# A change to a kernel

A Trainium2 kernel in raw Bass. Each change is traced through the code before it is run; then its result is given, and at the end why.

## The inputs

The reference program's inputs, by name, type and shape:

~~~text
x: float32 [4096, 128]
adj: float32 [4096, 4096]
L0_gnn_d_list: float32 [3, 4096]
L0_gnn_weight: float32 [128, 128]
L0_gnn_filt: float32 [3, 4096]
L0_gnn_bias: float32 [128]
L1_gnn_t: float32 [1]
L1_gnn_alpha: float32 [1]
L1_gnn_W: float32 [128, 128]
L1_gnn_b: float32 [128]
L2_gnn_W1: float32 [128, 128]
L2_gnn_b1: float32 [128]
L2_gnn_W2: float32 [128, 128]
L2_gnn_b2: float32 [128]
L3_gnn_W: float32 [128, 256]
L3_gnn_b: float32 [128]
~~~

## The kernel

This version passes the check below. Parts that the changes do not touch are left out, as marked.

~~~python
from contextlib import ExitStack
import concourse.bass as bass
from concourse import mybir
F32 = mybir.dt.float32
F16 = mybir.dt.float16
BF16 = mybir.dt.bfloat16
U32 = mybir.dt.uint32
ALU = mybir.AluOpType
ACT = mybir.ActivationFunctionType
AXX = mybir.AxisListType.X
P = 128
CHUNK = 512
TPC = CHUNK // P
KEPT = 7
UNIT = 5
STORES = [(0, 3), (3, 5)]
LAG = 3
X_PARTS = 4
TOP = 4
WIDE = 4
# ... lines 21 to 26 stand in the diff
OPERAND = [0, 1, 0, 1, 1, 0]
def gnn_kernel(nc, x, adj, d_list, w0, filt, bias0, alpha, w1, b1, wz, bz, w2, b2, w3, b3, out):
    N, D = x.shape
    JD = d_list.shape[0]
    KT = N // P
    NCH = N // CHUNK
    NAT_UNITS = KT // TPC
    XT_PART = KT // X_PARTS
    UPC = (KT - KEPT) // UNIT
    assert D == P and UPC * UNIT + KEPT == KT and NCH % 2 == 0
    at_dram = nc.dram_tensor("at_scratch", [NCH, UPC, P, UNIT * 2 * CHUNK], F16).ap()
    x_dram = [None, nc.dram_tensor("x1_scratch", [N, D], F32).ap(), nc.dram_tensor("x2_scratch", [N, D], F32).ap(),
              nc.dram_tensor("x3_scratch", [N, D], F32).ap()]
    x_dram[0] = x
    y_dram = nc.dram_tensor("y_scratch", [N, D], F32).ap()
    res_dram = nc.dram_tensor("res_scratch", [N, D], F32).ap()
    with ExitStack() as ctx:
# ... lines 44 to 47 left out
        def sem(name):
            return ctx.enter_context(nc.semaphore(name))
        kept = sb("kept", [P, NCH, KEPT, 2, CHUNK], F16)
        slot_elems = UNIT * 2 * CHUNK
        nat_elems = TPC * CHUNK * 2
        region = sb("region", [P, 4 * nat_elems + 2 * slot_elems], F16)
        ring = [region[:, s * slot_elems:(s + 1) * slot_elems].rearrange("p (k h n) -> p k h n", k=UNIT, h=2)
# ... lines 55 to 65 left out
        def chunk_buffer(s):
            at = (TILE_SLOTS + s) * tile_elems
# ... lines 68 to 71 left out
        yop = [sb(f"yop{b}", [P, 2, KT, D], F16) for b in range(2)]
# ... lines 73 to 76 left out
        t_nat = sb("t_nat", [P, TPC, D], F32)
# ... lines 78 to 83 left out
        gath = [gath_all[:, t, :, :] for t in range(TPC)]
# ... lines 85 to 117 left out
        S = bias[3][:, :].rearrange("p (t r) -> p t r", r=TOP)
# ... lines 119 to 122 left out
        pt = [ps(f"pt{b}", [P, CHUNK]) for b in range(4)]
# ... lines 124 to 128 left out
        wide = [acc[0][:, :], acc[1][:, :], pnat[:, :, :].rearrange("p t f -> p (t f)"), pxT[:, :]]
# ... lines 130 to 132 left out
        def late_acc(c):
            return wide[c] if c < WIDE else pt[c % 2][:, :]
        par_loaded, late_loaded, consts, ident_made = [sem(f"par_loaded{q}") for q in range(2)], sem("late_loaded"), sem("consts"), sem("ident_made")
        x0_loaded = [sem(f"x0_loaded{q}") for q in range(X_PARTS)]
        y0_ready = sem("y0_ready")
        setup_pe, setup_dve = sem("setup_pe"), sem("setup_dve")
        nat_loaded = [sem(f"nat_loaded{s}") for s in range(4)]
        rows_summed_act, rows_summed_dve = sem("rows_summed_act"), sem("rows_summed_dve")
        tr_done, high_done, low_done = sem("tr_done"), sem("high_done"), sem("low_done")
        stage_used = sem("stage_used")
        stage_stored = [[sem(f"stage_stored{s}_{part}") for part in range(len(STORES))] for s in range(2)]
        unit_loaded = [sem(f"unit_loaded{s}") for s in range(UPC)]
        unit_used = sem("unit_used")
        acc_full, hT_ready, nat_full, nat_read = sem("acc_full"), sem("hT_ready"), sem("nat_full"), sem("nat_read")
        xT_full, xT_ready, zT_read = sem("xT_full"), sem("xT_ready"), sem("zT_read")
        xin_loaded, xin_free, sum_loaded = sem("xin_loaded"), sem("xin_free"), sem("sum_loaded")
        var_ready, std_ready, yop_ready = sem("var_ready"), sem("std_ready"), sem("yop_ready")
        xout_ready, xout_stored = sem("xout_ready"), sem("xout_stored")
        z_ready = sem("z_ready")
        chain_dve, rows_closed = sem("chain_dve"), sem("rows_closed")
        sq_ready, sqT_full, sqT_ready = sem("sq_ready"), sem("sqT_full"), sem("sqT_ready")
        near_full, near_copied, near_used = sem("near_full"), sem("near_copied"), sem("near_used")
        d2_ready, S_ready, deg_ready, root_ready = sem("d2_ready"), sem("S_ready"), sem("deg_ready"), sem("root_ready")
        dinv_ready, yhi_ready, yw_full, yw_ready = sem("dinv_ready"), sem("yhi_ready"), sem("yw_full"), sem("yw_ready")
        x2_loaded = [sem(f"x2_loaded{b}") for b in range(2)]
        y_stored = [sem(f"y_stored{b}") for b in range(2)]
        tile_loaded = [sem(f"tile_loaded{s}") for s in range(TILE_SLOTS)]
        tile_used = sem("tile_used")
        late_loaded_unit = [sem(f"late_loaded_unit{s}") for s in range(UPC)]
        late_used = sem("late_used")
# ... lines 163 to 169 stand in the diff
        ALL = [0, 1, 2, 3, 4, 5]
        XT = [2, 3, 4, 5]
        XTS = [2, 4, 5]
        XIN = [1, 2, 4, 5]
        XINL = [1, 2]
        YOP = [0, 1, 2, "y", 4]
# ... lines 176 to 188 stand in the diff
            with eng.Fori(1, NCH // 2) as pair:
                body(pair * 2, 0, pair)
                body(pair * 2 + 1, 1, pair)
        def first(c):
            return isinstance(c, int) and c == 0
        def rows(t, c):
            return t[bass.ds(c * CHUNK, CHUNK), :].rearrange("(t p) f -> p t f", p=P)
        def per_row(v, c):
            return v[:, bass.ds(c * TPC, TPC)].unsqueeze(2).to_broadcast([P, TPC, D])
        def over_tiles(v):
            return v[:, :].unsqueeze(1).to_broadcast([P, TPC, D])
        PARAM_LOADS = [(t_nat[:, 0, :], w1), (t_nat[:, 1:3, :], w3.rearrange("o (h f) -> o h f", h=2)),
# ... lines 201 to 208 left out
        def _(sp):
            def load_natural(c, par, m):
                for u in range(NAT_UNITS):
                    s = u % 4
                    if not (isinstance(c, int) and c == 0 and u < 4):
                        before = c * NAT_UNITS + (u - 4) + 1
                        sp.wait_ge(tr_done, before * TPC)
                        sp.nop(nofuse=True)
                        half = c * (NAT_UNITS // 2) + (u - 4) // 2 + 1
                        sp.wait_ge(rows_summed_dve if u % 2 == 0 else rows_summed_act, half)
# ... lines 219 to 225 left out
            sp.wait_ge(tr_done, NCH * KT)
            sp.wait_ge(rows_summed_dve, NCH * NAT_UNITS // 2)
            sp.wait_ge(rows_summed_act, NCH * NAT_UNITS // 2)
            sp.wait_ge(acc_full, NCH)
            for s in range(2):
                for part in range(len(STORES)):
                    sp.wait_ge(stage_stored[s][part], 16 * NCH * UPC // 2)
            def stream(p):
                def units(c, par, m):
                    for u in range(UPC):
                        if p > 1 or not isinstance(c, int) or c > 0:
                            if u == UPC - 1:
                                sp.wait_ge(acc_full, p * NCH + c)
                            else:
                                sp.wait_ge(unit_used, ((p - 1) * NCH + c - 1) * (UPC - 1) + u + 1)
                        sp.dma_start(ring[u].rearrange("p k h n -> p (k h n)"),
                                     at_dram[bass.ds(c, 1), u, :, :].rearrange("c p n -> (c p) n")
                                     ).then_inc(unit_loaded[u], 16)
                each_chunk(sp, units)
            stream(1)
# ... lines 246 to 251 stand in the diff
                    n = (kt - KEPT) * WIDE + c
                    if n >= TILE_SLOTS:
                        sp.wait_ge(tile_used, n - TILE_SLOTS + 1)
# ... lines 255 to 272 stand in the diff
            pool.memset(ones3[:, :], 0.0).then_inc(ident_made, 1)
            pool.memset(eps_ln[:, :], 1e-5).then_inc(consts, 1)
            pool.memset(eps_d2[:, :], 1e-10).then_inc(consts, 1)
            pool.memset(gath_all[:, :, :, :], 0.0).then_inc(consts, 1)
            pool.wait_ge(ident_made, 2)
            pool.memset(ones3[0:3, :], 1.0).then_inc(consts, 1)
            pool.affine_select(out=ident[:, :], in_=ident[:, :], compare_op=ALU.not_equal, fill=1.0, base=0,
                               pattern=[[-1, P]], channel_multiplier=1).then_inc(ident_made, 1)
            for dst, src in PARAM_LOADS[1::2]:
                pool.dma_start(dst, src).then_inc(par_loaded[1], 16)
            def store_units(c, par, m):
                for u in range(UPC):
                    s = (par * UPC + u) % 2
                    for part, (k0, k1) in enumerate(STORES):
                        pool.wait_ge(low_done, c * KT + KEPT + u * UNIT + k1)
                        pool.nop(nofuse=True)
                        cols = slice(k0 * 2 * CHUNK, k1 * 2 * CHUNK)
                        pool.dma_start(at_dram[bass.ds(c, 1), u, :, cols].rearrange("c p n -> (c p) n"),
                                       stage_flat[s][:, cols]).then_inc(stage_stored[s][part], 16)
            each_chunk(pool, store_units)
            def load_xin(p, source, c, first):
# ... lines 294 to 296 left out
                pool.dma_start(xin[:, :, :], rows(source, c)).then_inc(xin_loaded, 16)
# ... lines 298 to 304 left out
            for dst, src in [(w2_sb[:, :], w2), (bias[4][:, :], b2.partition_broadcast(P)),
                             (bias[5][:, :], b3.partition_broadcast(P))]:
                pool.dma_start(dst, src).then_inc(late_loaded, 16)
            def load_x2(g):
                pool.dma_start(x2_in[g % 2], rows(x_dram[2], g)).then_inc(x2_loaded[g % 2], 16)
            pool.wait_ge(acc_full, 4 * NCH)
            load_x2(0)
            load_x2(1)
            for g in range(NCH):
                pool.wait_ge(yw_ready, g + 1)
                pool.dma_start(rows(y_dram, g), yw[g % 2]).then_inc(y_stored[g % 2], 16)
                if g + 2 < NCH:
                    pool.wait_ge(yop_ready, nth(YOP, "y", g))
                    pool.wait_ge(xT_full, nth(XT, 4, g))
                    load_x2(g + 2)
            pool.wait_ge(near_used, KT)
            for b in range(2):
                pool.wait_ge(y_stored[b], 16 * NCH // 2)
            for c in range(NCH):
                for t in range(TPC):
                    if c > 0:
                        pool.wait_ge(gath_used, (c - 1) * TPC + t + 1)
                    if c > 0 or t >= 2:
                        before = c * TPC + t - 2
                        pool.wait_ge(gath_loaded[before % TPC], 16 * TOP * (before // TPC + 1))
                    for r in range(TOP):
                        pool.indirect_dma_start(gath[t][:, r, :], None, y_dram,
                                                bass.IndirectOffsetOnAxis(ap=idx8(c * TPC + t)[:, r:r + 1], axis=0)
                                                ).then_inc(gath_loaded[t], 16)
# ... lines 334 to 342 stand in the diff
                act.wait_ge(xT_full, nth(XT, p, c))
                if not (p == 2 and isinstance(c, int) and c == 0):
                    act.wait_ge(nat_full, n - 1)
                    act.wait_ge(hT_ready, n - 1)
                turned = late_turn if p == 5 else pxT
                nc.scalar.activation(xT[:, :], turned[:, :], ACT.Copy,
                                     scale=one_alpha[:, 0:1] if p == 2 else 1.0).then_inc(xT_ready, 1)
            if p in (0, 1, 3, 4, 5):
                act.wait_ge(acc_full, n)
                if not (p == 0 and isinstance(c, int) and c == 0):
                    act.wait_ge(nat_full, n - 1)
                nc.scalar.activation(hT[:, :], late_acc(c) if p >= 4 else acc[par][:, :], ACT.Copy,
                                     scale=1.0 / (A_SCALE * Y_SCALE[p - 1])).then_inc(hT_ready, 1)
            if p in (1, 2, 5):
                act_finish(act, p, c)
        def act_finish(act, p, c):
            act.wait_ge(var_ready, nth(XIN, p, c))
            nc.scalar.activation(std[:, :], mv[:, :, 1], ACT.Sqrt, bias=eps_ln[:, 0:1]).then_inc(std_ready, 1)
            target = {1: x_dram[1], 2: x_dram[2], 4: x_dram[3], 5: out}[p]
            act.wait_ge(xout_ready, nth(XIN, p, c))
            act.nop(nofuse=True)
            act.dma_start(rows(target, c), xout[:, :, :]).then_inc(xout_stored, 16)
        @block.scalar
        def _(act):
            for dst, src in PARAM_LOADS[::2]:
                act.dma_start(dst, src).then_inc(par_loaded[0], 16)
            act.wait_ge(consts, 3)
            def split_high(c, par, m):
                for kt in range(KT):
# ... lines 372 to 375 left out
                    else:
                        u = (kt - KEPT) // UNIT
                        s = (par * UPC + u) % 2
                        if (kt - KEPT) % UNIT == 0 and not (isinstance(c, int) and c * UPC + u < 2):
                            if u == 1:
                                act.wait_ge(acc_full, c)
                            else:
                                act.wait_ge(stage_used, c * (UPC - 1) + u - 1 if u > 1 else c * (UPC - 1))
                        for part, (k0, k1) in enumerate(STORES):
                            if (kt - KEPT) % UNIT == k0 and not (isinstance(c, int) and c * UPC + u < 2):
                                act.wait_ge(stage_stored[s][part], 16 * (m * UPC + (par * UPC + u) // 2))
                        dst = stage[s][:, (kt - KEPT) % UNIT, 0, :]
                    nc.scalar.activation(dst, pt[kt % 4][:, :], ACT.Copy, scale=A_SCALE).then_inc(high_done, 1)
# ... lines 389 to 409 left out
            def third(c, par, m):
                act_epilogue(act, 3, c, par)
                act.wait_ge(sqT_full, c + 1)
                nc.scalar.activation(sqT[0:3, bass.ds(c * CHUNK, CHUNK)], sq_bank(par), ACT.Copy).then_inc(sqT_ready, 1)
            each_chunk(act, third)
            def load_res(c):
                if c >= 2:
                    act.wait_ge(res_stored[c % 2], 16 * (c // 2))
                act.dma_start(res[c % 2], rows(x_dram[2], c)).then_inc(res_loaded[c % 2], 16)
            def store_res(c):
                act.wait_ge(nat_read, nth(ALL, 4, c))
                act.dma_start(rows(res_dram, c), res[c % 2]).then_inc(res_stored[c % 2], 16)
            def load_sum(c):
                act.wait_ge(res_stored[c % 2], 16 * (c // 2 + 1))
                if c > 0:
                    act.wait_ge(xin_free, nth(XIN, 4, c) - 1)
                act.dma_start(xin[:, :, :], rows(res_dram, c)).then_inc(sum_loaded, 16)
# ... lines 427 to 438 left out
            def turned_x2(g):
                act.wait_ge(xT_full, nth(XT, 4, g))
                if g > 0:
                    act.wait_ge(yw_full, g)
                nc.scalar.activation(xT[:, :], late_turn[:, :], ACT.Copy).then_inc(xT_ready, 1)
# ... lines 444 to 451 left out
            def scale_yw(g):
                act.wait_ge(yw_full, g + 1)
                if g >= 2:
                    act.wait_ge(y_stored[g % 2], 16 * (g // 2))
# ... lines 456 to 460 left out
            for i in range(KT + TPC + 1):
                if i < KT:
                    if i >= 2:
                        act.wait_ge(near_used, i - 1)
                    for j in range(NCH):
                        n = i * NCH + j
                        act.wait_ge(near_full, n + 1)
                        nc.scalar.activation(near[i % 2][:, j * CHUNK:(j + 1) * CHUNK], pt[n % NEAR_BANKS][:, :],
                                             ACT.Copy).then_inc(near_copied, 1)
# ... lines 470 to 503 stand in the diff
        @block.vector
        def _(dve):
            count = [0]
            def step(ins):
                count[0] = count[0] + 1
                ins.then_inc(chain_dve, 1)
                dve.wait_ge(chain_dve, count[0])
            steps_of = {}
            start_of = {}
            def counted(kind, c, body):
                if isinstance(c, int) and c == 0:
                    start_of[kind] = count[0]
                else:
                    count[0] = c * steps_of[kind] + start_of[kind]
                before = count[0]
                body()
                if isinstance(c, int) and c == 0:
                    steps_of[kind] = count[0] - before
            def close(kind, chunks=NCH):
                count[0] = start_of[kind] + chunks * steps_of[kind]
            def split(p, src, c):
                buf = yop[OPERAND[p + 1]]
                hi, lo = buf[:, 0, bass.ds(c * TPC, TPC), :], buf[:, 1, bass.ds(c * TPC, TPC), :]
                step(nc.vector.tensor_scalar(hi, src, Y_SCALE[p], None, ALU.mult))
                nc.vector.scalar_tensor_tensor(lo, src, Y_SCALE[p], hi, ALU.mult, ALU.subtract).then_inc(yop_ready, 1)
# ... lines 529 to 545 left out
            def residual(c):
                b = c % 2
                dve.wait_ge(res_loaded[b], 16 * (c // 2 + 1))
                step(nc.vector.tensor_tensor(res[b], res[b], over_tiles(bias[4]), ALU.add))
                dve.wait_ge(nat_full, nth(ALL, 4, c))
                for t in range(TPC):
                    last = nc.vector.scalar_tensor_tensor(res[b][:, t, :], late_nat[:, t, :],
                                                          dinv2[:, c * TPC + t:c * TPC + t + 1], res[b][:, t, :],
                                                          ALU.mult, ALU.add)
                last.then_inc(nat_read, 1)
            def mix(c):
                for t in range(TPC):
                    dve.wait_ge(gath_loaded[t], 16 * TOP * (c + 1))
                    step(nc.vector.tensor_tensor(gath[t], gath[t], S[:, c * TPC + t, :].unsqueeze(2)
                                                 .to_broadcast([P, TOP, D]), ALU.mult))
                    nc.vector.tensor_reduce(t_nat[:, t, :], gath[t].rearrange("p r f -> p f r"), AXX, ALU.add
                                            ).then_inc(gath_used, 1)
                dve.wait_ge(gath_used, (c + 1) * TPC)
                dve.wait_ge(sum_loaded, 16 * (c + 1))
                step(nc.vector.tensor_tensor(t_nat[:, :, :], t_nat[:, :, :], xin[:, :, :], ALU.add))
                dve.sem_inc(xin_free, 1)
                layernorm(4, c)
                split(4, xout[:, :, :], c)
            def epilogue(p, c, par):
                n = nth(ALL, p, c)
                if p == 2:
                    dve.wait_ge(xT_ready, nth(XTS, p, c))
                    dve.wait_ge(acc_full, n)
                    dve.wait_ge(nat_full, n - 1)
                    nc.vector.scalar_tensor_tensor(hT[:, :], acc[par][:, :], alpha_acc[:, 0:1], xT[:, :], ALU.mult,
                                                   ALU.add).then_inc(hT_ready, 1)
                dve.wait_ge(nat_full, n)
                if p == 0:
                    nc.vector.tensor_tensor(t_nat[:, :, :], pnat[:, :, :], per_row(scale, c), ALU.mult).then_inc(nat_read, 1)
                    dve.wait_ge(nat_read, n)
                    split(0, t_nat[:, :, :], c)
                    return
                if p == 1:
                    dve.wait_ge(xin_loaded, 16 * nth(XINL, p, c))
                    nc.vector.tensor_tensor(t_nat[:, :, :], pnat[:, :, :], xin[:, :, :], ALU.add).then_inc(nat_read, 1)
                    dve.wait_ge(nat_read, n)
                    dve.sem_inc(xin_free, 1)
                    step(nc.vector.tensor_tensor(t_nat[:, :, :], t_nat[:, :, :], over_tiles(bias[1]), ALU.add))
                if p in (2, 3):
                    factor = {2: inv_deg, 3: dinv}[p]
                    nc.vector.tensor_tensor(t_nat[:, :, :], pnat[:, :, :], per_row(factor, c), ALU.mult).then_inc(nat_read, 1)
                    dve.wait_ge(nat_read, n)
                    step(nc.vector.tensor_tensor(t_nat[:, :, :], t_nat[:, :, :], over_tiles(bias[p]), ALU.add))
                if p == 5:
# ... lines 595 to 602 stand in the diff
                    dve.wait_ge(xin_loaded, 16 * nth(XINL, p, c))
                    step(nc.vector.scalar_tensor_tensor(t_nat[:, :, :], t_nat[:, :, :], 0.0, xin[:, :, :],
                                                        ALU.max, ALU.add))
                    dve.sem_inc(xin_free, 1)
                if p == 3:
                    if isinstance(c, int) and c == 0:
                        dve.wait_ge(xout_stored, 16 * nth(XIN, 2, NCH - 1))
                    else:
                        dve.wait_ge(xT_full, nth(XT, 3, c) - 1)
                    step(nc.vector.scalar_tensor_tensor(xout[:, :, :], t_nat[:, :, :], 0.1, t_nat[:, :, :],
                                                        ALU.mult, ALU.max))
                    dve.sem_inc(z_ready, 1)
                    step(nc.vector.tensor_tensor(xin[:, :, :], xout[:, :, :], xout[:, :, :], ALU.mult))
                    step(nc.vector.tensor_reduce(sq[:, bass.ds(c * TPC, TPC)], xin[:, :, :], AXX, ALU.add))
                    if not (isinstance(c, int) and c < 2):
                        dve.wait_ge(sqT_full, c - 1)
                    step(nc.vector.tensor_scalar(sq_rest[:, 0:TPC], sq[:, bass.ds(c * TPC, TPC)],
# ... lines 620 to 626 left out
                    dve.wait_ge(xT_full, nth(XT, 3, c))
# ... lines 628 to 639 left out
            def y0_part(q):
# ... lines 641 to 643 left out
                nc.vector.scalar_tensor_tensor(yop[0][:, 1, tiles_q, :], x0[:, tiles_q, :], Y_SCALE[-1],
                                               yop[0][:, 0, tiles_q, :], ALU.mult, ALU.subtract).then_inc(y0_ready, 1)
# ... lines 646 to 661 left out
            def split_low(c, par, m):
                for kt in range(KT):
                    g = c * KT + kt
                    dve.wait_ge(high_done, g + 1)
                    if kt < KEPT:
                        hi = kept[:, bass.ds(c, 1), kt, 0, :].rearrange("p c n -> p (c n)")
                        lo = kept[:, bass.ds(c, 1), kt, 1, :].rearrange("p c n -> p (c n)")
                    else:
                        s = (par * UPC + (kt - KEPT) // UNIT) % 2
                        hi, lo = (stage[s][:, (kt - KEPT) % UNIT, h, :] for h in range(2))
# ... lines 672 to 710 left out
            def search(i):
                dve.wait_ge(near_copied, (i + 1) * NCH)
                step(nc.vector.max(top8[:, i, :], near[i % 2]))
                nc.vector.max_index(idx8(i), top8[:, i, :], near[i % 2]).then_inc(near_used, 1)
# ... lines 715 to 734 left out
            def low_y(g):
                dve.wait_ge(yhi_ready, g + 1)
                for t in range(TPC):
                    kt = g * TPC + t
                    last = nc.vector.scalar_tensor_tensor(yop[1][:, 1, kt, :], x2_in[g % 2][:, t, :], dinv2y[:, kt:kt + 1],
                                                          yop[1][:, 0, kt, :], ALU.mult, ALU.subtract)
                last.then_inc(yop_ready, 1)
            for i in range(KT + TPC - 1):
                if i < KT:
                    search(i)
                g, step_of = divmod(i - TPC + 1, TPC)
                if g >= 0:
                    if step_of == 0:
                        distances(g)
                    elif step_of == 1:
                        degree_sums(g)
                    elif step_of == 2:
                        scales(g)
# ... lines 753 to 767 stand in the diff
            elif p == 4:
                pe.wait_ge(x2_loaded[c % 2], 16 * (c // 2 + 1))
                src = x2_in[c % 2]
            else:
                if p == 2:
# ... lines 773 to 780 stand in the diff
                    pe.wait_ge(yw_ready, c)
            elif not first(c):
                if p == 3:
                    pe.wait_ge(zT_read, c)
                else:
                    pe.wait_ge(xT_ready, nth(XTS, p, c) - 1)
            elif p == 3:
                pe.wait_ge(xT_ready, nth(XTS, 2, NCH - 1))
            elif p == 5:
                pe.wait_ge(xT_ready, nth(XTS, 4, NCH - 1))
                pe.wait_ge(yw_ready, NCH)
            turned = late_turn if p >= 4 else pxT
            for t in range(TPC):
                last = nc.tensor.transpose(turned[:, t * P:(t + 1) * P], src[:, t, :], ident[:, :])
            last.then_inc(xT_full, 1)
        def pe_project(pe, p, c):
            n = nth(ALL, p, c)
            pe.wait_ge(hT_ready, n)
            if p == 5:
                pe.wait_ge(xT_ready, nth(XTS, 5, c))
            if not (p == 0 and first(c)):
                pe.wait_ge(nat_read, n - 1)
            into = late_nat if p >= 4 else pnat[:, :, :]
            for t in range(TPC):
                h = hT[:, t * P:(t + 1) * P]
                if p == 1:
                    last = nc.tensor.transpose(into[:, t, :], h, ident[:, :])
                elif p == 5:
                    nc.tensor.matmul(into[:, t, :], xT[:, t * P:(t + 1) * P], wT[:, 1, :], start=True, stop=False)
                    last = nc.tensor.matmul(into[:, t, :], h, wT[:, 2, :], start=False, stop=True)
                else:
                    w = {0: w0_sb[:, :], 2: wT[:, 0, :], 3: wz_sb[:, :], 4: w2_sb[:, :]}[p]
                    last = nc.tensor.matmul(into[:, t, :], h, w, start=True, stop=True)
            last.then_inc(nat_full, 1)
        def pe_project_x2(pe, g):
            pe.wait_ge(xT_ready, nth(XTS, 4, g))
            for t in range(TPC):
                last = nc.tensor.matmul(util_nat[:, t, :], xT[:, t * P:(t + 1) * P], w2_sb[:, :], start=True, stop=True)
            last.then_inc(yw_full, 1)
        def pe_squares(pe, c, par):
            pe.wait_ge(sq_ready, c + 1)
            if not (isinstance(c, int) and c < 2):
                pe.wait_ge(sqT_ready, c - 1)
            for t in range(TPC):
                last = nc.tensor.transpose(sq_bank(par)[:, t * P:(t + 1) * P], sq_parts[par][:, t, :], ident16)
            last.then_inc(sqT_full, 1)
# ... lines 827 to 835 stand in the diff
            if PROJECT_AT[p] == kt:
                pe_project(pe, p, c)
        def pe_epilogue(pe, p, c):
            for kt in range(KT):
                pe_epilogue_at(pe, kt, p, c)
        def products(p, into, kt, high, low):
            y = yop[OPERAND[p]]
            nc.tensor.matmul(into, y[:, 0, kt, :], high, start=(kt == 0), stop=False)
            nc.tensor.matmul(into, y[:, 0, kt, :], low, start=False, stop=False)
            return nc.tensor.matmul(into, y[:, 1, kt, :], high, start=False, stop=(kt == KT - 1))
        @block.tensor
        def _(pe):
# ... lines 848 to 857 left out
            def transposing_chunk(c, par, m):
                def products_of(kt):
                    pe.wait_ge(low_done, c * KT + kt + 1)
                    if kt < KEPT:
                        hi, lo = (kept[:, bass.ds(c, 1), kt, h, :].rearrange("p c n -> p (c n)") for h in range(2))
                    else:
                        s = (par * UPC + (kt - KEPT) // UNIT) % 2
                        hi, lo = (stage[s][:, (kt - KEPT) % UNIT, h, :] for h in range(2))
                    if first(c) and kt % XT_PART == 0:
                        pe.wait_ge(y0_ready, kt // XT_PART + 1)
                    if kt == 0 and not (isinstance(c, int) and c < 2):
                        pe.wait_ge(hT_ready, c - 1)
                    last = products(0, acc[par][:, :], kt, hi, lo)
                    if kt == KT - 1:
                        last.then_inc(acc_full, 1)
# ... lines 873 to 895 left out
            def product_pass(p, before):
                source = p - 1
                def chunk(c, par, m):
                    n = nth(ALL, p, c)
                    pe.wait_ge(hT_ready, n - 2)
                    for kt in range(KT):
                        if first(c) and kt % TPC == 0:
                            pe.wait_ge(yop_ready, nth(YOP, source, kt // TPC))
                        if kt < KEPT:
                            hi, lo = (kept[:, bass.ds(c, 1), kt, h, :].rearrange("p c n -> p (c n)") for h in range(2))
                        else:
# ... lines 907 to 909 left out
                            hi, lo = (ring[u][:, (kt - KEPT) % UNIT, h, :] for h in range(2))
                        last = products(p, acc[par][:, :], kt, hi, lo)
                        if kt == KT - 1:
                            last.then_inc(acc_full, 1)
# ... lines 914 to 930 left out
            def closeness(i):
                zh, zl = (zT[:, h, i * P:(i + 1) * P] for h in range(2))
                for j in range(NCH):
                    n = i * NCH + j
                    cols = slice(j * CHUNK, (j + 1) * CHUNK)
                    into = pt[n % NEAR_BANKS][:, :]
                    if n >= NEAR_BANKS:
                        pe.wait_ge(near_copied, n - NEAR_BANKS + 1)
                    nc.tensor.matmul(into, zh, zT[:, 0, cols], start=True, stop=False)
                    nc.tensor.matmul(into, zh, zT[:, 1, cols], start=False, stop=False)
                    nc.tensor.matmul(into, zl, zT[:, 0, cols], start=False, stop=False)
                    nc.tensor.matmul(into, ones3[:, :], sqT[:, cols], start=False, stop=True).then_inc(near_full, 1)
            def wide_products(kt):
                pe.wait_ge(yop_ready, nth(YOP, "y", kt // TPC))
                for c in range(WIDE):
                    if kt < KEPT:
                        hi, lo = (kept[:, c, kt, h, :] for h in range(2))
                    else:
                        n = (kt - KEPT) * WIDE + c
                        pe.wait_ge(tile_loaded[n % TILE_SLOTS], 16 * (n // TILE_SLOTS + 1))
                        hi, lo = (tiles[n % TILE_SLOTS][:, h, :] for h in range(2))
                    last = products(4, late_acc(c), kt, hi, lo)
                    if kt == KT - 1:
# ... lines 954 to 1032 stand in the diff
_INS = ["x", "adj", "L0_gnn_d_list", "L0_gnn_weight", "L0_gnn_filt", "L0_gnn_bias", "L1_gnn_alpha", "L1_gnn_W",
        "L1_gnn_b", "L2_gnn_W1", "L2_gnn_b1", "L2_gnn_W2", "L2_gnn_b2", "L3_gnn_W", "L3_gnn_b"]
def kernel(**inputs):
    import numpy as np
    import concourse.bacc as bacc
    from concourse.bass_utils import run_bass_kernel_spmd
# ... lines 1039 to 1048 left out
~~~

## The check

Each version is built for the chip and then run in the instruction-level simulator with its race detector on. The run must end, and the outputs must be finite and agree with the reference within bounds. A version can fail by a data race, a semaphore race, a deadlock, NaN or inf, wrong values, a read of memory that it has not written, or a refusal by the build. The simulator fills memory that was never written with NaN and refuses most reads of bytes that still belong to an earlier tile.

## Change 1, to the kernel above

~~~diff
--- before.py
+++ after.py
@@ -21,6 +21,10 @@
 TILE_SLOTS = 5
 NEAR_BANKS = 3
 LAST = 5
+X3_BUFFERS = 3
+WIDE_AT = {8: 0, 9: 1, 11: 2, 12: 7, 14: 3, **{i: i - 8 for i in range(16, 32)}}
+WIDE_REST = [4, 5, 6, 24, 25, 26, 27, 28, 29, 30, 31]
+LATE_AT = {25: 0, 27: 1, 29: 2}
 A_SCALE = 64.0
 Z_SCALE = 16.0
 Y_SCALE = {-1: 256.0, 0: 16.0, 1: 128.0, 2: 512.0, 3: 512.0, 4: 128.0}
@@ -163,7 +167,7 @@
         res_loaded = [sem(f"res_loaded{b}") for b in range(2)]
         res_stored = [sem(f"res_stored{b}") for b in range(2)]
         gath_used, x3_used = sem("gath_used"), sem("x3_used")
-        x3_loaded = [sem(f"x3_loaded{t}") for t in range(TPC)]
+        x3_loaded = [sem(f"x3_loaded{t}") for t in range(X3_BUFFERS)]
         gath_loaded = [sem(f"gath_loaded{t}") for t in range(TPC)]
         def nth(passes, p, c):
             return passes.index(p) * NCH + c + 1
@@ -176,13 +180,20 @@
         LATE = ([(4, c, u) for c in range(WIDE, NCH) for u in range(UPC)]
                 + [(5, c, u) for u in range(UPC) for c in range(WIDE)]
                 + [(5, c, u) for c in range(WIDE, NCH) for u in range(UPC)])
-        def late_slot(k):
-            return (k + 2) % UPC
+        def late_slot(p, c, u):
+            if p == 4:
+                return (u + 2) % UPC
+            return (c + 2) % UPC if c < WIDE else (u + 1) % UPC
+        LATE_SLOTS = [late_slot(*unit) for unit in LATE]
+        def ends_chunk(k):
+            p, c, u = LATE[k]
+            return u == UPC - 1 and not (p == 5 and c < WIDE)
         def late_released(k):
-            p, c, u = LATE[k]
-            if u == UPC - 1:
-                return acc_full, nth(ALL, p, c)
-            return late_used, sum(1 for unit in LATE[:k + 1] if unit[2] < UPC - 1)
+            if ends_chunk(k):
+                return acc_full, nth(ALL, *LATE[k][:2])
+            return late_used, sum(1 for before in range(k + 1) if not ends_chunk(before))
+        def late_loads(slot, k):
+            return LATE_SLOTS[:k].count(slot)
         def each_chunk(eng, body):
             body(0, 0, 0)
             body(1, 1, 0)
@@ -246,6 +257,13 @@
             stream(2)
             stream(3)
             sp.wait_ge(acc_full, 4 * NCH)
+            def load_late(k):
+                p, c, u = LATE[k]
+                slot = LATE_SLOTS[k]
+                if slot in LATE_SLOTS[:k]:
+                    sp.wait_ge(*late_released(max(b for b in range(k) if LATE_SLOTS[b] == slot)))
+                sp.dma_start(ring[slot].rearrange("p k h n -> p (k h n)"), at_dram[c, u, :, :]
+                             ).then_inc(late_loaded_unit[slot], 16)
             for kt in range(KEPT, KT):
                 u, k = divmod(kt - KEPT, UNIT)
                 for c in range(WIDE):
@@ -255,18 +273,16 @@
                     sp.dma_start(tiles[n % TILE_SLOTS].rearrange("p h n -> p (h n)"),
                                  at_dram[c, u, :, k * 2 * CHUNK:(k + 1) * 2 * CHUNK]
                                  ).then_inc(tile_loaded[n % TILE_SLOTS], 16)
-            sp.wait_ge(near_used, KT)
-            for k, (p, c, u) in enumerate(LATE):
-                if k == UPC - 2:
-                    sp.wait_ge(acc_full, nth(ALL, 4, WIDE - 1))
-                    sp.wait_ge(yop_ready, nth(YOP, "y", NCH - 1))
-                    sp.wait_ge(xT_full, nth(XT, 4, NCH - 1))
-                    for b in range(2):
-                        sp.wait_ge(y_stored[b], 16 * NCH // 2)
-                if k >= UPC:
-                    sp.wait_ge(*late_released(k - UPC))
-                sp.dma_start(ring[late_slot(k)].rearrange("p k h n -> p (k h n)"), at_dram[c, u, :, :]
-                             ).then_inc(late_loaded_unit[late_slot(k)], 16)
+                if kt in LATE_AT:
+                    sp.wait_ge(near_used, KT)
+                    load_late(LATE_AT[kt])
+            sp.wait_ge(acc_full, nth(ALL, 4, WIDE - 1))
+            sp.wait_ge(yop_ready, nth(YOP, "y", NCH - 1))
+            sp.wait_ge(xT_full, nth(XT, 4, NCH - 1))
+            for b in range(2):
+                sp.wait_ge(y_stored[b], 16 * NCH // 2)
+            for k in range(len(LATE_AT), len(LATE)):
+                load_late(k)
         @block.gpsimd
         def _(pool):
             pool.memset(ident[:, :], 0.0).then_inc(ident_made, 1)
@@ -334,9 +350,9 @@
             pool.wait_ge(gath_used, NCH * TPC)
             pool.wait_ge(xout_stored, 16 * nth(XIN, 4, NCH - 1))
             for c in range(NCH):
-                if c >= TPC:
-                    pool.wait_ge(x3_used, c - TPC + 1)
-                pool.dma_start(gath[c % TPC], rows(x_dram[3], c)).then_inc(x3_loaded[c % TPC], 16)
+                if c >= X3_BUFFERS:
+                    pool.wait_ge(x3_used, c - X3_BUFFERS + 1)
+                pool.dma_start(gath[c % X3_BUFFERS], rows(x_dram[3], c)).then_inc(x3_loaded[c % X3_BUFFERS], 16)
         def act_epilogue(act, p, c, par):
             n = nth(ALL, p, c)
             if p in (2, 5):
@@ -470,34 +486,32 @@
                 g, step_of = divmod(i - TPC - 1, TPC)
                 if g >= 0:
                     if step_of == 0:
+                        turned_x2(g)
                         weights(g)
                     elif step_of == 1:
                         degrees(g)
-                        turned_x2(g)
                     elif step_of == 2:
                         high_y(g)
                     else:
                         scale_yw(g)
             act.wait_ge(xT_ready, nth(XTS, 4, NCH - 1))
             load_res(1)
+            act_epilogue(act, 4, 0, None)
+            act_epilogue(act, 4, 1, None)
+            store_res(0)
             for c in range(NCH):
-                act_epilogue(act, 4, c, None)
-                if c >= 1:
-                    store_res(c - 1)
-                if 2 <= c <= 4:
-                    load_res(c)
-                if c == 3:
-                    load_sum(0)
-                if 4 <= c < NCH - 1:
-                    load_res(c + 1)
-                if c >= 4:
-                    act_finish(act, 4, c - 4)
-                    load_sum(c - 3)
-            store_res(NCH - 1)
-            for c in range(4, NCH):
+                if c + 2 < NCH:
+                    if c > 0:
+                        load_res(c + 2)
+                    else:
+                        act_epilogue(act, 4, 2, None)
+                        load_res(2)
+                load_sum(c)
+                if 0 < c and c + 2 < NCH:
+                    act_epilogue(act, 4, c + 2, None)
+                if c + 1 < NCH:
+                    store_res(c + 1)
                 act_finish(act, 4, c)
-                if c < NCH - 1:
-                    load_sum(c + 1)
             for c in range(NCH):
                 act_epilogue(act, 5, c, None)
             act.wait_ge(xout_stored, 16 * nth(XIN, 5, NCH - 1))
@@ -595,8 +609,8 @@
                     nc.vector.tensor_tensor(t_nat[:, :, :], late_nat, over_tiles(bias[5]), ALU.add).then_inc(nat_read, 1)
                     dve.wait_ge(nat_read, n)
                 if p == 5:
-                    dve.wait_ge(x3_loaded[c % TPC], 16 * (c // TPC + 1))
-                    step(nc.vector.scalar_tensor_tensor(t_nat[:, :, :], t_nat[:, :, :], 0.0, gath[c % TPC],
+                    dve.wait_ge(x3_loaded[c % X3_BUFFERS], 16 * (c // X3_BUFFERS + 1))
+                    step(nc.vector.scalar_tensor_tensor(t_nat[:, :, :], t_nat[:, :, :], 0.0, gath[c % X3_BUFFERS],
                                                         ALU.max, ALU.add))
                     dve.sem_inc(x3_used, 1)
                 if p == 2:
@@ -753,15 +767,14 @@
                     else:
                         low_y(g)
             dve.wait_ge(late_loaded, 16 * LATE_PARAMS)
+            residual(0)
             for c in range(NCH):
-                residual(c)
-                if c >= 4:
-                    mix(c - 4)
-            for c in range(4, NCH):
+                if c + 1 < NCH:
+                    residual(c + 1)
                 mix(c)
             for c in range(NCH):
                 epilogue(5, c, None)
-        def pe_turn(pe, p, c):
+        def pe_turn(pe, p, c, x3=None):
             if p == 3:
                 pe.wait_ge(z_ready, c + 1)
                 src = xout
@@ -773,8 +786,9 @@
                     pe.wait_ge(xin_loaded, 16 * nth(XINL, p, c))
                     src = xin
                 else:
-                    pe.wait_ge(x3_loaded[c % TPC], 16 * (c // TPC + 1))
-                    src = gath[c % TPC]
+                    buffer, loads = x3
+                    pe.wait_ge(x3_loaded[buffer], 16 * loads)
+                    src = gath[buffer]
             if p == 4:
                 pe.wait_ge(xT_ready, nth(XTS, 4, c) - 1)
                 if c > 0:
@@ -827,9 +841,6 @@
         TURN_AT = {2: 2, 3: 20}
         PROJECT_AT = {0: 8, 1: 4, 2: 10, 3: 3}
         SQUARES_AT = 26
-        PROJECT4_AT = {(4, 12): 0, (4, 22): 1, (5, 2): 2, (5, 14): 3, (5, 26): 4, (6, 8): 5, (7, 8): 6}
-        TURN5_AT = {(4, 1): 0, (4, 9): 1, (4, 22): 2, (5, 6): 3, (5, 18): 4, (6, 9): 5, (7, 4): 6, (7, 16): 7}
-        PROJECT5_AT = {(4, 7): 0, (4, 20): 1, (5, 4): 2, (5, 16): 3, (6, 7): 4, (7, 2): 5, (7, 14): 6}
         def pe_epilogue_at(pe, kt, p, c):
             if TURN_AT.get(p) == kt:
                 pe_turn(pe, p, c)
@@ -954,79 +965,95 @@
                         last.then_inc(acc_full, 1)
                     elif kt >= KEPT:
                         last.then_inc(tile_used, 1)
-            FIRST, LAST_IN = 8, 28
             for i in range(KT):
                 closeness(i)
-                g, step_of = divmod(i - TPC - 2, TPC)
+                g, step_of = divmod(i - TPC - 1, TPC)
                 if g >= 0 and step_of == 0:
                     pe_turn(pe, 4, g)
                 if g >= 0 and step_of == 1:
                     pe_project_x2(pe, g)
-                if FIRST <= i < LAST_IN:
-                    wide_products(i - FIRST)
-            pe_turn(pe, 4, NCH - 1)
-            for kt in range(LAST_IN - FIRST, LAST_IN - FIRST + TPC):
+                if i in WIDE_AT:
+                    wide_products(WIDE_AT[i])
+            for n, kt in enumerate(WIDE_REST):
                 wide_products(kt)
-            pe_project_x2(pe, NCH - 1)
-            for kt in range(LAST_IN - FIRST + TPC, KT - TPC):
-                wide_products(kt)
-            def kept_products(p, c, kt):
-                hi, lo = (kept[:, c, kt, h, :] for h in range(2))
-                products(p, late_acc(c), kt, hi, lo)
-            def unit_products(p, c, u, at=None):
-                k = LATE.index((p, c, u))
-                pe.wait_ge(late_loaded_unit[late_slot(k)], 16 * (k // UPC + 1))
-                for within in range(UNIT):
-                    kt = KEPT + u * UNIT + within
-                    if p == 5 and c == 0:
-                        pe.wait_ge(yop_ready, nth(YOP, 4, kt // TPC))
-                    hi, lo = (ring[late_slot(k)][:, within, h, :] for h in range(2))
-                    last = products(p, late_acc(c), kt, hi, lo)
-                    if at is not None:
-                        at(kt)
-                if u == UPC - 1:
-                    last.then_inc(acc_full, 1)
-                else:
-                    last.then_inc(late_used, 1)
+                if n == 0:
+                    pe_turn(pe, 4, NCH - 1)
+                if n == 1:
+                    pe_project_x2(pe, NCH - 1)
+            pe_project(pe, 4, 0)
             pe.wait_ge(near_copied, KT * NCH)
-            for kt in range(KEPT):
-                kept_products(4, WIDE, kt)
-            for kt in range(KT - TPC, KT):
-                wide_products(kt)
-            for c in range(WIDE, NCH):
-                def inserts(kt, c=c):
-                    if (c, kt) in PROJECT4_AT:
-                        pe_project(pe, 4, PROJECT4_AT[c, kt])
-                if c >= WIDE + 2:
-                    pe.wait_ge(hT_ready, nth(ALL, 4, c - 2))
-                if c > WIDE:
-                    for kt in range(KEPT):
-                        kept_products(4, c, kt)
-                        inserts(kt)
-                for u in range(UPC):
-                    unit_products(4, c, u, inserts)
+            def narrow_chunks(p, inserts):
+                with pe.Fori(0, (NCH - WIDE) // 2) as pair:
+                    for par in range(2):
+                        c = pair * 2 + (WIDE + par)
+                        into = pt[par][:, :]
+                        pe.wait_ge(hT_ready, pair * 4 + nth(ALL, p, par))
+                        for kt in range(KT):
+                            if kt < KEPT:
+                                hi, lo = (kept[:, bass.ds(c, 1), kt, h, :].rearrange("p c n -> p (c n)") for h in range(2))
+                            else:
+                                u, within = divmod(kt - KEPT, UNIT)
+                                slot = late_slot(p, WIDE, u)
+                                if within == 0:
+                                    before = late_loads(slot, LATE.index((p, WIDE, u)))
+                                    pe.wait_ge(late_loaded_unit[slot], (pair * 2 + (before + par + 1)) * 16)
+                                hi, lo = (ring[slot][:, within, h, :] for h in range(2))
+                            last = products(p, into, kt, hi, lo)
+                            if kt == KT - 1:
+                                last.then_inc(acc_full, 1)
+                            elif kt >= KEPT and within == UNIT - 1:
+                                last.then_inc(late_used, 1)
+                            inserts(pair, par, kt)
+            def inserts4(pair, par, kt):
+                for k, at in enumerate([(0, 10), (1, 4), (1, 20)]):
+                    if (par, kt) == at:
+                        pe_project(pe, 4, pair * 3 + (k + 1))
+            narrow_chunks(4, inserts4)
+            def kept_column(kt, first=False, last=False):
+                y = yop[OPERAND[5]]
+                yh, yl = (y[:, h, bass.ds(kt, 1), :].rearrange("p t f -> p (t f)") for h in range(2))
+                for c in range(WIDE):
+                    hi, lo = (kept[:, c, bass.ds(kt, 1), h, :].rearrange("p t n -> p (t n)") for h in range(2))
+                    nc.tensor.matmul(wide[c], yh, hi, start=first, stop=False)
+                    nc.tensor.matmul(wide[c], yh, lo, start=False, stop=False)
+                    product = nc.tensor.matmul(wide[c], yl, hi, start=False, stop=last)
+                    if last:
+                        product.then_inc(acc_full, 1)
+            def unit_columns(u):
+                y = yop[OPERAND[5]]
+                pe.wait_ge(yop_ready, u + nth(YOP, 4, 3))
+                for c in range(WIDE):
+                    slot = late_slot(5, c, 0)
+                    before = late_loads(slot, LATE.index((5, c, 0)))
+                    pe.wait_ge(late_loaded_unit[slot], (u + (before + 1)) * 16)
+                    for within in range(UNIT):
+                        yh, yl = (y[:, h, bass.ds(u * UNIT + (KEPT + within), 1), :].rearrange("p t f -> p (t f)")
+                                  for h in range(2))
+                        hi, lo = (ring[slot][:, within, h, :] for h in range(2))
+                        nc.tensor.matmul(wide[c], yh, hi, start=False, stop=False)
+                        nc.tensor.matmul(wide[c], yh, lo, start=False, stop=False)
+                        product = nc.tensor.matmul(wide[c], yl, hi, start=False, stop=False)
+                    product.then_inc(late_used, 1)
+                kept_column(u + 1)
             pe.wait_ge(hT_ready, nth(ALL, 4, WIDE - 1))
-            for kt in range(KEPT):
-                pe.wait_ge(yop_ready, nth(YOP, 4, kt // TPC))
-                for c in range(WIDE):
-                    kept_products(5, c, kt)
-                if kt == 2:
-                    pe_project(pe, 4, NCH - 1)
-            for u in range(UPC):
-                for c in range(WIDE):
-                    unit_products(5, c, u)
-            for c in range(WIDE, NCH):
-                def inserts(kt, c=c):
-                    if (c, kt) in PROJECT5_AT:
-                        pe_project(pe, 5, PROJECT5_AT[c, kt])
-                    if (c, kt) in TURN5_AT:
-                        pe_turn(pe, 5, TURN5_AT[c, kt])
-                pe.wait_ge(hT_ready, nth(ALL, 4, c + 2) if c < WIDE + 2 else nth(ALL, 5, c - 2))
-                for kt in range(KEPT):
-                    kept_products(5, c, kt)
-                    inserts(kt)
-                for u in range(UPC):
-                    unit_products(5, c, u, inserts)
+            pe.wait_ge(yop_ready, nth(YOP, 4, 0))
+            kept_column(0, first=True)
+            with pe.Fori(0, 2) as u:
+                unit_columns(u)
+            pe_project(pe, 4, NCH - 1)
+            with pe.Fori(2, UPC) as u:
+                unit_columns(u)
+            pe_turn(pe, 5, 0, (0, 1))
+            kept_column(KEPT - 1, last=True)
+            pe_project(pe, 5, 0)
+            pe_turn(pe, 5, 1, (1, 1))
+            def inserts5(pair, par, kt):
+                for k, at in enumerate([(0, 8), (1, 2), (1, 16)]):
+                    if (par, kt) == at:
+                        c = k + 2
+                        pe_project(pe, 5, pair * 3 + (k + 1))
+                        pe_turn(pe, 5, pair * 3 + c, (c % X3_BUFFERS, pair + (c // X3_BUFFERS + 1)))
+            narrow_chunks(5, inserts5)
             pe_project(pe, 5, NCH - 1)
 LATE_PARAMS = 3
 SETUP_DVE = 5
~~~

### Trace

1. Hunks in order.
- Constants: `X3_BUFFERS`, `WIDE_AT`, `WIDE_REST`, `LATE_AT`; `x3_loaded` shrinks to 3.
- `late_slot`, `ends_chunk`, `late_released`, `late_loads`: ring slots and release counts.
- SP: `load_late`; k=0..2 are issued inside the tile loop.
- Pool: x3 loads go into `gath[c % 3]`.
- ACT: `turned_x2` one step earlier; pass-4 tail reordered (`res`, `xin`, `hT`).
- DVE: x3 index; `residual(c+1)` before `mix(c)`.
- `pe_turn` takes `x3`; insert tables removed.
- PE: new wide order, `narrow_chunks` on `pt[0..1]`, `kept_column`, `unit_columns`.

2. Sizes. `WIDE_REST` ends at 31, so KT=32, NCH=8, UPC=5. `nth(ALL,4,c)`=33+c, `nth(ALL,5,c)`=41+c, `nth(YOP,"y",g)`=25+g, `nth(YOP,4,c)`=33+c, `nth(XT,4,g)`=17+g, `nth(XTS,4,g)`=9+g, `nth(XIN,4,c)`=17+c.

3. Wide order. kt 0,1,2,7,3 at i=8,9,11,12,14, kt 8..23 at i=16..31, then 4,5,6,24..31: all 32, kt 0 first (`start`), kt 31 last. Streamed kt ascend, so n=(kt-7)*4+c still matches `tile_used`. kt 23 at i=31 needs low_y(5); DVE runs low_y(g) at i=4g+6 after ACT's high_y(g) at i=4g+7, which is 27 for g=5. kt 8 at i=16 needs high_y(2) at i=15; kt 7 at i=12 needs high_y(1) at i=11. Each lies behind PE.

4. Turn of x2. PE turns g at i=4g+5 after closeness(i); ACT copies near i, then `turned_x2(g)` waits `xT_full`>=17+g and `yw_full`>=g (PE i=4g+2). The turn needs `yw_ready`>=g from scale_yw(g-1) at ACT i=4g+4, and `x2_loaded`, which for g≥2 needs low_y(g-2) and earlier stores. For g=7, ACT i=33 waits on the turn placed after wide kt 4 (needs y 1 only); project follows kt 5; scale_yw(7) at i=36 follows. kt 28 needs high_y(7) at i=35, reachable.

5. SP early loads. After tiles of kt 25, `near_used`>=32 needs only closeness(31), which PE passes after kt 22. No cycle. Slots 2,3,4 for k=0..2 equal the old slots, with the same `near_used` wait; slots 0,1 (k=3,4) come after the four retained waits.

6. Late slots. Pass 4: k=0..19, slot (u+2)%5; chunk c releases 4 `late_used` and one `acc_full`. k=5 waits `late_used`>=1; k=9 waits `acc_full`>=37 (chunk 4 end). PE wait: before=0, (2·pair+par+1)·16, which fits. Pass 5 wide: slots 2,3,4,0, each loaded 4 times before, so (u+5)·16. k=20 waits `late_used`>=13 for (4,7,0); k=24 waits 17, the first `unit_columns` increment. Narrow pass 5: slot 1 has before=4, previous user k=19, `acc_full`>=40; slot 2 has before=9, previous (5,0,4), `late_used`>=33. One load per slot is in flight, so the counts are unambiguous.

7. `hT_ready` in `narrow_chunks(4)`: 33,34,37,38. pair 1 overwrites `pt[0]` after chunk 4's copy (37). Is 34 reachable at (pair 0, par 1)? ACT's epilogue(4,1) needs `nat_full`>=33 from project(4,0), issued before. At pair 1, 37 needs ACT epilogue(4,4) in trip c=2, after `load_res(4)`, `load_sum(2)` (`xin_free`>=18, mix 1) and `nat_full`>=36 from project(4,3) at (0,1,kt 20). mix(1) follows residual(2), needing project(4,2) at (0,1,kt 4). project(4,3) needs `hT_ready`>=36 from trip c=1, `nat_read`>=35. All earlier. 38 needs project(4,4) at (1,0,kt 10), which needs residual(3): earlier. Pass 5 waits 41,42,45,46, with 41 covering both pass-4 reads (39, 40) of `pt[0]`, `pt[1]`.

8. ACT pass-4 tail and `res`. `load_res(c+2)` waits `res_stored[c%2]`>=16·(c//2+1), met by store c, issued in trip c-1. `store_res(c+1)` waits residual(c+1), which follows mix(c-1) and needs project(4,c+1), hence hT(c+1), made in an earlier trip. mix(c-1)'s layernorm needs act_finish(c-1), which precedes. For c=6: `store_res(7)` needs project(4,7), after `unit_columns` 0,1 with `yop_ready`>=37 (mix 4), already done. `unit_columns(2..4)` need 38,39,40, covering kt up to 21, 26, 31 (chunks 5,6,7). u=0 covers kt 11 (chunk 2) under 36. No cycle.

9. `res_stored` values. `load_sum(c)` and `load_res(c+2)` wait for store c; store c+2 waits residual(c+2), which needs `load_res(c+2)` and is issued later on ACT. `load_res(1)` and the first `res[0]` load are unchanged. Closed.

10. `kept_column(0, first=True)` on `wide`. `hT_ready`>=36 covers the pass-4 reads. Is `late_nat` or `late_turn` in one of the `wide` banks? Their definitions are left out; project(4,7) ran inside the open groups before the change too (kt 2), and with `start=True` a shared bank would have broken it then. New is `pe_turn(5,0)` before `kept_column(6, last=True)`; `late_turn` was written during open pass-4 wide groups in the closeness loop, so it is outside those banks. kept columns: 0, 1..5 through u+1, 6 last. `acc_full` 41..44 follows 40.

11. Does `late_turn` share a bank with `pt[0]`/`pt[1]`, `late_nat` or `util_nat`? Left out. Among printed waits: turn(5,0) waits `xT_ready`>=16 and `yw_ready`>=8; later turns wait the previous `xT` copy. project(4,0) needs `nat_read`>=32 and `hT_ready`>=33; ACT issues that copy after scale_yw(7), so `util_nat` is already read.

12. x3 buffers. turn c uses (c%3, c//3+1): k=0 gives buffer 2, pair+1 (c=2→1, c=5→2); k=1 buffer 0, pair+2 (c=3→2, c=6→3); k=2 buffer 1, pair+2 (c=4→2, c=7→3). Correct. Pool's load c waits `x3_used`>=c-2, from DVE epilogue(5,c-3), which waits `nat_full` of project(5,c-3), issued after turn(5,c-3) on PE, so the PE read is covered. Turn c follows project(c-1), so no cycle. Turn(5,0) needs `xout_stored` for chunk 7, from ACT's last act_finish, independent of later PE work.

13. ACT pass 5: xT copy c waits `nat_full`>=40+c, `hT_ready`>=40+c; hT copy waits `acc_full`>=41+c. project(5,4) at (1,0,8) needs chunk 4; project(5,5) at (1,1,2) chunk 5; project(5,6) at (1,1,16) needs `acc_full`>=47, chunk 6 = (1,0), done. Pair 1, par 0 waits 45: hT(5,4) follows xT copy 4 (turn 4 at (0,1,16)) and act_finish(5,3), needing project(5,3), issued. par 1 waits 46: turn 5 at (1,0,8). Reachable.

14. `xin` at `load_sum(0)`: no `xin_free` wait, as before; pass-3 use of `xin` on DVE precedes residual(0), which `res_stored[0]` follows. `xout` reuse is in the omitted layernorm. The `hT` overwrite against the earlier project's read is closed by `nat_full`>=n-1.

15. Build. `pe_project` with a loop-valued c: `first(c)` and `nth` accept it. `pe_turn(5, c)` takes the `not first(c)` path. Register-offset stationary operands `yh`, `yl` via `bass.ds` are new; the Trainium skill does not say whether a weight load accepts a register address, nor how many registers the waits may take. In pass 4, `within` is only evaluated for kt>=7.

16. Weighing. No printed wait cycle, count mismatch or unordered access was found. The riskiest new access is the overwrite of `pt[par]` in `narrow_chunks`, closed by `pe.wait_ge(hT_ready, pair * 4 + nth(ALL, p, par))` and `near_copied`>=256. Residual risk is a build refusal of the register-offset weights or aliasing in omitted lines. The forecast is a pass.

Verdict before the run: it passes the check (chance of passing: 62 in 100).

### Result

The version passed the check. It also gave the right result on a Trainium2 chip.

## Why change 1 passed

A near version failed with a data race:

~~~text
RaceCondition: Single-core race (core 0)
READ(region) without proper synchronization with prior op WRITE(region) that updates res_loaded0 to 48, but this READ only waited on res_loaded0 >= 32. The prior op is SDMA packets on HWDGE queue of Activation (qActDynamicHW) engines 0,1,2,3,4,5,6,7,8,9,10,11,12,13,14,15 (#28 on engine 0).
Prior Instruction I-3483 : ACT DMACopy wait:S[res_stored0]>=16 out=[dt.float32@region_set+12800:[[13312, 128], [128, 4], [1, 128]]] in=[dt.float32@x2_scratch_set+131072:[[128, 128], [16384, 4], [1, 128]]] queue=qActDynamicHW mode=Copy oob_is_err=True cce_op=AluOpType.bypass single_packet=False ant_dge_precooked=True  update:S[res_loaded0]+=16
[cut]
~~~

From that version to this one:

~~~diff
--- before.py
+++ after.py
@@ -503,5 +503,5 @@
                 if c + 2 < NCH:
                     if c > 0:
-                        load_res(c + 1)
+                        load_res(c + 2)
                     else:
                         act_epilogue(act, 4, 2, None)
~~~

The tightest place is the reuse of `res[0]` and `res[1]` in ACT's reordered pass-4 loop. The Trainium skill page "DMA: Bandwidth & Descriptors" gives the rule: a wait for a DMA's full completion count orders a later access after its data. The code gives the counts: `residual(c)` waits `res_loaded[b]` >= `16 * (c // 2 + 1)`, so each chunk must be loaded exactly once, in order.

`load_res(c + 2)` keeps this. `res[0]` gets chunks 0, 2, 4, 6 at counts 16, 32, 48, 64. The load of chunk 4 waits `res_stored[0]` >= 32, which is `store_res(2)`, itself behind `nat_read` >= 35 from `residual(2)`.

In the near version, trip c=1 calls `load_res(c + 1)`, loading chunk 2 again after trip 0's `load_res(2)`. That is I-3483: its offset 131072 = 2·512·128 is chunk 2. Its wait `res_stored0>=16` was already met by `store_res(0)`. It raises `res_loaded0` to 48. The reader that waited for 32 is likely the bias add in `residual(2)`, which nothing orders against that write. Chunk 7 would also never be loaded (not run).

The trace in hindsight. Steps 8 and 9 decided it: they tie `load_res(c+2)` to store c and place store c+2 behind `residual(c+2)`. Neither counted `res_loaded` against the waits in `residual`, which is the count the near version breaks. Step 16 ranked the `pt[par]` overwrite as riskiest instead.

Several steps rested on left-out lines: step 9 (first `res[0]` load), steps 10 and 11 (banks of `late_turn`, `late_nat`, `util_nat`) and step 14 (layernorm). Step 10 also argued from the earlier kernel. The build and the chip run settle step 15's doubt about register-offset `yh`, `yl` for this kernel. The check reported no conflict from the aliasing left open in steps 10 and 11.

To carry over. When loads into a two-buffer rotation are moved between a prologue and a loop, list per buffer which chunk each load brings and the semaphore count it produces. Confirm that each chunk is loaded once, at the count its reader waits for, and after the store that frees the buffer.
